# A change to a kernel

A Trainium2 kernel in Tile for eight cores. Each change is traced through the code before it is run; then its result is given, and at the end why.

## The inputs

From the reference program:

~~~python
kernel_name = 'mk_macaron_d1_jaxref_r4_257eb4'
_drawn_inputs = setup_float32
def setup_float32(seed: int=0):
    np.random.seed(seed)
    _w = jnp.asarray
    def _L0_attn_setup():
        import jax, jax.numpy as jnp
        import numpy as np
        MASK_VAL = -1000000000.0
        D_MODEL = 256
        N_HEADS = 16
        key = jax.random.key(0)
        ks = jax.random.split(key, 7)
        b, n, d = (2, 512, D_MODEL)
        def xavier(k, shape):
            fan_in, fan_out = (shape[1], shape[0])
            lim = float(np.sqrt(6.0 / (fan_in + fan_out)))
            return jax.random.uniform(k, shape, jnp.float32, -lim, lim)
        return {'x': jax.random.normal(ks[0], (b, n, d), jnp.float32), 'Wq': xavier(ks[1], (d, d)), 'bq': jnp.zeros((d,), jnp.float32), 'Wkv': xavier(ks[2], (2 * d, d)), 'bkv': jnp.zeros((2 * d,), jnp.float32), 'Wo': xavier(ks[3], (d, d)), 'bo': jnp.zeros((d,), jnp.float32)}
    _L0_attn_in = _L0_attn_setup()
    def _L0_ffn_setup():
        import jax, jax.numpy as jnp
        import numpy as np
        CAPACITY_FACTOR = 1.25
        key = jax.random.key(0)
        ks = jax.random.split(key, 6)
        B, S, H, E = (4, 1024, 256, 8)
        scale = 1.0 / np.sqrt(H)
        return {'tokens': jax.random.normal(ks[0], (B, S, H), dtype=jnp.float32), 'gate_w': jax.random.normal(ks[1], (E, H), dtype=jnp.float32) * scale, 'w1': jax.random.normal(ks[2], (E, H, H), dtype=jnp.float32) * scale, 'b1': jax.random.normal(ks[3], (E, H), dtype=jnp.float32) * 0.01, 'w2': jax.random.normal(ks[4], (E, H, H), dtype=jnp.float32) * scale, 'b2': jax.random.normal(ks[5], (E, H), dtype=jnp.float32) * 0.01}
    _L0_ffn_in = _L0_ffn_setup()
    _d = {'L0_attn_x': _L0_attn_in['x'], 'L0_attn_Wq': _L0_attn_in['Wq'], 'L0_attn_bq': _L0_attn_in['bq'], 'L0_attn_Wkv': _L0_attn_in['Wkv'], 'L0_attn_bkv': _L0_attn_in['bkv'], 'L0_attn_Wo': _L0_attn_in['Wo'], 'L0_attn_bo': _L0_attn_in['bo'], 'L0_ffn_gate_w': _L0_ffn_in['gate_w'], 'L0_ffn_w1': _L0_ffn_in['w1'], 'L0_ffn_b1': _L0_ffn_in['b1'], 'L0_ffn_w2': _L0_ffn_in['w2'], 'L0_ffn_b2': _L0_ffn_in['b2']}
    _x0 = _d['L0_attn_x']
    _d['L0_attn_x'] = jax.random.normal(jax.random.fold_in(jax.random.key(0), 1), (8, 1024, 256), dtype=_x0.dtype)
    del _x0
    return _d
def setup_float32(seed=0):
    import zlib
    import numpy as np
    out = dict(_drawn_inputs(seed))
    spreads = {'L0_attn_bq': (0.0, 0.8), 'L0_attn_bkv': (0.0, 0.1), 'L0_attn_bo': (0.0, 0.1)}
    factors = {}
    for name, (base, spread) in spreads.items():
        noise = np.random.default_rng([zlib.crc32(name.encode()), seed]).standard_normal(out[name].shape)
        drawn = base * np.exp(spread * noise) if base else spread * noise
        out[name] = jnp.asarray(drawn.astype(out[name].dtype))
    for name, factor in factors.items():
        out[name] = (out[name] * factor).astype(out[name].dtype)
    return out
def setup_inputs():
    return {k: jnp.asarray(v).astype(jnp.bfloat16) for k, v in setup_float32(0).items()}
~~~

## The kernel

This version passes the check below.

~~~python
from concourse import mybir, bass
from concourse.masks import make_identity
BF = mybir.dt.bfloat16
F32 = mybir.dt.float32
I32 = mybir.dt.int32
AF = mybir.ActivationFunctionType
ALU = mybir.AluOpType
AX = mybir.AxisListType
RANKS = [list(range(8))]
EPS = 1e-5
CAP = 1280.0
def input_shard_spec():
    return {"L0_attn_x": (("core_a", "core_b", "hbm"), None, None)}
class K:
    pass
CHUNKS = [[0], [1], [2, 3], [4, 5], [6, 7]]
CH = {t: (c, i) for c, ts in enumerate(CHUNKS) for i, t in enumerate(ts)}
def load_all(k):
    nc, c = k.nc, k.const
    ins = k.ins
    x = ins["L0_attn_x"]
    k.xs = [c.tile([128, len(ts), 256], BF, name=f"xs{i}") for i, ts in enumerate(CHUNKS)]
    k.wq = c.tile([128, 2, 256], BF, name="wq")
    k.wkv = c.tile([128, 4, 256], BF, name="wkv")
    k.wo = c.tile([128, 2, 256], BF, name="wo")
    k.gate = c.tile([8, 256], BF, name="gate")
    k.brow = c.tile([1, 4, 256], BF, name="brow")
    warm = c.tile([1, 2], F32, name="warm")
    nc.vector.memset(warm[:], 0.0)
    def ldx(i, eng):
        a, b = 128 * CHUNKS[i][0], 128 * CHUNKS[i][-1] + 128
        eng.dma_start(out=k.xs[i][:], in_=x[0, a:b, :].rearrange("(t p) d -> p t d", p=128))
    wkv = ins["L0_attn_Wkv"][:, :].rearrange("(o p) i -> p o i", p=128)
    ldx(0, nc.sync)
    nc.scalar.dma_start(out=k.wq[:], in_=ins["L0_attn_Wq"][:, :].rearrange("(o p) i -> p o i", p=128))
    nc.sync.dma_start(out=k.wkv[:, 0:2], in_=wkv[:, 0:2])
    k.bqkb = c.tile([128, 4], BF, name="bqkb")
    nc.scalar.dma_start(out=k.bqkb[:, 0:2], in_=ins["L0_attn_bq"][:].rearrange("(g p) -> p g", p=128))
    nc.scalar.dma_start(out=k.bqkb[:, 2:4], in_=ins["L0_attn_bkv"][0:256].rearrange("(g p) -> p g", p=128))
    nc.scalar.activation(warm[:], warm[:], AF.Exp)
    ldx(1, nc.sync)
    ldx(2, nc.sync)
    nc.sync.dma_start(out=k.wkv[:, 2:4], in_=wkv[:, 2:4])
def load_late(k, what):
    nc, ins = k.nc, k.ins
    if what in (3, 4):
        nc.vector.memset(k.xs[what][:, 0, 0:2], 0.0)
        a, b = 128 * CHUNKS[what][0], 128 * CHUNKS[what][-1] + 128
        nc.sync.dma_start(out=k.xs[what][:], in_=ins["L0_attn_x"][0, a:b, :].rearrange("(t p) d -> p t d", p=128))
        return
    nc.vector.memset(k.gate[:, 0:2], 0.0)
    nc.vector.memset(k.wo[:, 0, 0:2], 0.0)
    nc.vector.memset(k.brow[:, :, 0:2], 0.0)
    nc.sync.dma_start(out=k.gate[:], in_=ins["L0_ffn_gate_w"][:, :])
    nc.sync.dma_start(out=k.wo[:], in_=ins["L0_attn_Wo"][:, :].rearrange("(o p) i -> p o i", p=128))
    nc.sync.dma_start(out=k.brow[:, 2, :], in_=ins["L0_attn_bkv"][None, 256:512])
    nc.sync.dma_start(out=k.brow[:, 3, :], in_=ins["L0_attn_bo"][None, :])
def constants(k):
    nc, c = k.nc, k.const
    k.zer = c.tile([128, 512], BF, name="zer")
    nc.vector.memset(k.zer[:], 0.0)
    k.ident = c.tile([128, 128], BF, name="ident")
    make_identity(nc, k.ident[:])
    k.hsel = c.tile([128, 8], BF, name="hsel")
    nc.gpsimd.memset(k.hsel[:], 1.0)
    nc.gpsimd.affine_select(out=k.hsel[:], in_=k.hsel[:], compare_op=ALU.is_ge, fill=0.0, base=0, pattern=[[-16, 8]], channel_multiplier=1)
    nc.gpsimd.affine_select(out=k.hsel[:], in_=k.hsel[:], compare_op=ALU.is_ge, fill=0.0, base=15, pattern=[[16, 8]], channel_multiplier=-1)
    k.mhalf = c.tile([128, 2], F32, name="mhalf")
    nc.vector.memset(k.mhalf[:], -0.5)
    k.ones = c.tile([128, 128], BF, name="ones")
    nc.vector.memset(k.ones[:], 1.0)
    k.fail = c.tile([128, 1], BF, name="fail")
    nc.vector.memset(k.fail[:], 0.0)
    k.cm1 = c.tile([128, 8], F32, name="cm1")
    k.cm2 = c.tile([128, 8], F32, name="cm2")
    nc.vector.memset(k.cm1[:], 0.0)
    nc.vector.memset(k.cm2[:], 0.0)
    k.rstd = {}
    for i, ts in enumerate(CHUNKS):
        v = named(k, [128, len(ts), 24, 17], f"v{i}")
        nc.gpsimd.memset(v[:, :, :, 16], 1.0)
        vz = named(k, [128, len(ts), 8, 2, 17], f"vz{i}")
        nc.gpsimd.memset(vz[64:128, :, :, 0, :], 0.0)
        nc.gpsimd.memset(vz[0:64, :, :, 1, :], 0.0)
    k.l1s = c.tile([128, 8, 8], F32, name="l1s")
    for n, w in (("wqT", 256), ("wkT", 256), ("wvT", 256), ("woT", 264), ("wgl", 8)):
        setattr(k, n, c.tile([128, 2, w], BF, name=n))
def masks(k):
    nc, c = k.nc, k.const
    k.mask = c.tile([128, 192], BF, name="mask")
    nc.gpsimd.memset(k.mask[:], 1.0)
    for (p0, c0) in ((0, 0), (64, 0), (64, 64), (0, 128)):
        nc.gpsimd.affine_select(out=k.mask[p0:p0 + 64, c0:c0 + 64], in_=k.mask[p0:p0 + 64, c0:c0 + 64],
                                compare_op=ALU.is_ge, fill=0.0, base=0, pattern=[[1, 64]], channel_multiplier=-1)
def bias_cols(k):
    nc, c = k.nc, k.const
    k.bqk = c.tile([128, 4], F32, name="bqk")
    nc.gpsimd.tensor_copy(k.bqk[:], k.bqkb[:])
    k.hsel2 = c.tile([128, 8], BF, name="hsel2")
    nc.gpsimd.tensor_scalar(out=k.hsel2[:], in0=k.hsel[:], scalar1=10.25, scalar2=None, op0=ALU.mult)
def block_mask(k):
    nc, c = k.nc, k.const
    k.bm = c.tile([128, 8, 128], BF, name="bm")
    nc.vector.tensor_copy(k.bm[:], k.hsel[:].unsqueeze(2).to_broadcast([128, 8, 128]))
def named(k, shape, name):
    if name not in k.names:
        k.names[name] = k.const.tile(shape, BF, name=name)
    return k.names[name]
def psA(k, shape=(128, 512), dtype=F32):
    return k.pA.tile(list(shape), dtype, name="A", tag="A")
def psS(k, shape=(128, 2, 512), dtype=F32):
    return k.pS.tile(list(shape), dtype, name="S", tag="S")
def weights_qk(k, which):
    nc = k.nc
    src, dst = ((k.wq, k.wqT), (k.wkv, k.wkT))[which]
    ps = psA(k, (128, 1024), BF)
    for db in range(2):
        for ob in range(2):
            nc.tensor.transpose(ps[:, db * 256 + ob * 128: db * 256 + ob * 128 + 128], src[:, ob, db * 128:db * 128 + 128], k.ident[:])
    nc.scalar.copy(dst[:].rearrange("p d o -> p (d o)"), ps[:, 0:512])
def weights_v(k):
    nc = k.nc
    ps = psA(k, (128, 1024), BF)
    for db in range(2):
        for ob in range(2):
            nc.tensor.transpose(ps[:, db * 256 + ob * 128: db * 256 + ob * 128 + 128],
                                k.wkv[:, 2 + ob, db * 128:db * 128 + 128], k.ident[:])
    nc.scalar.copy(k.wvT[:], ps[:, 0:512].rearrange("p (d o) -> p d o", d=2))
def weights_rest(k):
    nc, c = k.nc, k.const
    gf = c.tile([8, 256], F32, name="gf")
    gm = c.tile([8, 1], F32, name="gm")
    nc.vector.tensor_reduce(out=gm[:], in_=k.gate[:], op=ALU.add, axis=AX.X)
    nc.vector.tensor_scalar(out=gm[:], in0=gm[:], scalar1=1.0 / 256.0, scalar2=None, op0=ALU.mult)
    nc.vector.tensor_scalar(out=gf[:], in0=k.gate[:], scalar1=gm[:, 0:1], scalar2=None, op0=ALU.subtract)
    ghl = c.tile([8, 2, 256], BF, name="ghl")
    nc.vector.tensor_copy(ghl[:, 0, :], gf[:])
    nc.vector.tensor_sub(ghl[:, 1, :], gf[:], ghl[:, 0, :])
    pg = psA(k, (128, 1024), BF)
    for i in range(2):
        for db in range(2):
            nc.tensor.transpose(pg[:, (i * 2 + db) * 8:(i * 2 + db) * 8 + 8], ghl[:, i, db * 128:db * 128 + 128], k.ident[0:8, 0:8])
    k.gT = c.tile([128, 2, 2, 8], BF, name="gT")
    nc.vector.tensor_copy(k.gT[:].rearrange("p a b e -> p (a b e)"), pg[:, 0:32])
def weights_out(k):
    nc, c = k.nc, k.const
    ps = psA(k, (128, 1024), BF)
    for fb in range(2):
        for ob in range(2):
            nc.tensor.transpose(ps[:, fb * 256 + ob * 128: fb * 256 + ob * 128 + 128],
                                k.wo[:, ob, fb * 128:fb * 128 + 128], k.ident[:])
    nc.vector.tensor_copy(k.woT[:, :, 0:256], ps[:, 0:512].rearrange("p (f o) -> p f o", f=2))
    pw = psA(k)
    for fb in range(2):
        n = 0
        for ob in range(2):
            for i in range(2):
                nc.tensor.matmul(pw[:, fb * 8:fb * 8 + 8], k.wo[:, ob, fb * 128:fb * 128 + 128], k.gT[:, i, ob, :],
                                 start=(n == 0), stop=(n == 3))
                n += 1
    for i in range(2):
        for b in range(2):
            nc.tensor.matmul(pw[:, 16 + i * 2 + b:17 + i * 2 + b], k.brow[:, 2 + i, b * 128:b * 128 + 128], k.ones[0:1, 0:1],
                             start=True, stop=True)
    wgf = c.tile([128, 2, 8], F32, name="wgf")
    bcol = c.tile([128, 4], BF, name="bcol")
    nc.vector.tensor_copy(wgf[:].rearrange("p a e -> p (a e)"), pw[:, 0:16])
    nc.vector.tensor_copy(bcol[:], pw[:, 16:20])
    nc.vector.tensor_copy(k.woT[:, :, 256:264], wgf[:])
    nc.vector.tensor_sub(k.wgl[:], wgf[:], k.woT[:, :, 256:264])
    pc = psA(k)
    nc.tensor.matmul(pc[0:1, 0:256], k.ones[0:1, 0:1], k.brow[:, 3, :], start=True, stop=False)
    nc.tensor.matmul(pc[0:1, 256:264], bcol[:, 2:3], k.gT[:, 0, 0, :], start=False, stop=False)
    nc.tensor.matmul(pc[0:1, 256:264], bcol[:, 3:4], k.gT[:, 0, 1, :], start=False, stop=False)
    nc.tensor.matmul(pc[0:1, 256:264], bcol[:, 2:3], k.gT[:, 1, 0, :], start=False, stop=False)
    nc.tensor.matmul(pc[0:1, 256:264], bcol[:, 3:4], k.gT[:, 1, 1, :], start=False, stop=False)
    for fb in range(2):
        nc.tensor.matmul(pc[0:1, 256:264], bcol[:, fb:fb + 1], k.wgl[:, fb, :], start=False, stop=False)
        nc.tensor.matmul(pc[0:1, 0:264], bcol[:, fb:fb + 1], k.woT[:, fb, :], start=False, stop=(fb == 1))
    cf = c.tile([1, 264], F32, name="cf")
    k.crow = c.tile([1, 2, 264], BF, name="crow")
    nc.vector.tensor_copy(cf[:], pc[0:1, 0:264])
    nc.vector.tensor_copy(k.crow[:, 0, :], cf[:])
    nc.vector.tensor_sub(k.crow[:, 1, :], cf[:], k.crow[:, 0, :])
    pb = psA(k)
    nc.tensor.matmul(pb[:, 0:264], k.ones[0:1, :], k.crow[:, 0, :], start=True, stop=False)
    nc.tensor.matmul(pb[:, 0:264], k.ones[0:1, :], k.crow[:, 1, :], start=False, stop=True)
    k.cb = c.tile([128, 264], F32, name="cb")
    nc.vector.tensor_copy(k.cb[:], pb[:, 0:264])
def ln_stats(k, c):
    nc, w = k.nc, k.work
    n = len(CHUNKS[c])
    xs = k.xs[c]
    t0 = CHUNKS[c][0]
    mv = k.const.tile([128, n, 2], F32, name=f"mv{c}")
    ve = k.const.tile([128, n], F32, name=f"ve{c}")
    for t in range(n):
        st = w.tile([128, 6], F32, name="st")
        nc.vector.bn_stats(out=st[:], in_=xs[:, t, :])
        nc.vector.bn_aggr(out=mv[:, t, :], in_=st[:])
    nc.vector.tensor_scalar(out=ve[:], in0=mv[:, :, 1], scalar1=EPS, scalar2=None, op0=ALU.add)
    rstd = k.const.tile([128, n], F32, name=f"rstd{c}")
    k.rstd[c] = rstd
    nc.gpsimd.tensor_tensor(out=rstd[:], in0=ve[:], in1=k.mhalf[:, 0:n], op=ALU.pow)
    k.mv[c], k.ve[c] = mv, ve
def ln_apply(k, c):
    nc = k.nc
    n = len(CHUNKS[c])
    t0 = CHUNKS[c][0]
    xs, mv = k.xs[c], k.mv[c]
    xn = k.const.tile([128, n, 256], BF, name=f"xn{c}")
    for t in range(n):
        nc.vector.tensor_scalar(out=xn[:, t, :], in0=xs[:, t, :], scalar1=mv[:, t, 0:1], scalar2=k.rstd[c][:, t:t + 1],
                                op0=ALU.subtract, op1=ALU.mult)
    k.xn[c] = xn
def xn_transpose(k, c, px):
    nc = k.nc
    n = len(CHUNKS[c])
    xn = k.xn[c]
    for t in range(n):
        for db in range(2):
            nc.tensor.transpose(px[:, db * 128 * n + t * 128:db * 128 * n + t * 128 + 128], xn[:, t, db * 128:db * 128 + 128], k.ident[:])
    xT = k.const.tile([128, 2, 128 * n], BF, name=f"xT{c}")
    nc.vector.tensor_copy(xT[:], px[:, 0:256 * n].rearrange("p (d n) -> p d n", d=2))
    k.xT[c] = xT
def qk_mm(k, c, which, ps):
    nc = k.nc
    m = 128 * len(CHUNKS[c])
    wT = (k.wqT, k.wkT)[which]
    for g in range(2):
        for db in range(2):
            nc.tensor.matmul(ps[:, g * m:g * m + m], wT[:, db, 128 * g:128 * g + 128], k.xT[c][:, db, :], start=(db == 0), stop=(db == 1))
def qk_evac(k, c, which, ps, act=False):
    nc = k.nc
    m = 128 * len(CHUNKS[c])
    dst = named(k, [128, 2, m], f"{'qk'[which]}T{c}")
    (k.qT, k.kT)[which][c] = dst
    if act:
        for g in range(2):
            nc.scalar.activation(dst[:, g, :], ps[:, g * m:g * m + m], AF.Identity, bias=k.bqk[:, 2 * which + g:2 * which + g + 1])
    else:
        nc.vector.tensor_tensor(out=dst[:], in0=ps[:, 0:2 * m].rearrange("p (g n) -> p g n", g=2),
                                in1=k.bqk[:, 2 * which:2 * which + 2].unsqueeze(2).to_broadcast([128, 2, m]), op=ALU.add)
def qk_part(k, c, which, ps, act=False):
    qk_mm(k, c, which, ps)
    qk_evac(k, c, which, ps, act)
def make_qb(k, c, mask):
    nc = k.nc
    for i, t in enumerate(CHUNKS[c]):
        qb = named(k, [128, 2, 8, 128], f"qB{t}")
        for g in range(2):
            nc.vector.tensor_tensor(out=qb[:, g], in0=k.qT[c][:, g, 128 * i:128 * i + 128].unsqueeze(1).to_broadcast([128, 8, 128]),
                                    in1=mask[:], op=ALU.mult)
        k.qB[t] = qb
def v_proj(k, c, act=False):
    nc = k.nc
    n = len(CHUNKS[c])
    xT = k.xT[c]
    v = named(k, [128, n, 24, 17], f"v{c}")
    k.v[c] = v
    wodd = k.wvT[:].rearrange("p d (q s j) -> p d q s j", s=2, j=16)
    for t in range(n):
        ps = psA(k)
        for db in range(2):
            nc.tensor.matmul(ps[:, 0:256], xT[:, db, t * 128:t * 128 + 128], k.wvT[:, db, :], start=(db == 0), stop=(db == 1))
        for half in range(2):
            src = t * 128 + 64 * (1 - half)
            for db in range(2):
                nc.tensor.matmul(ps[64 * half:64 * half + 64, 256:384], xT[:, db, src:src + 64], wodd[:, db, :, 1, :],
                                 start=(db == 0), stop=(db == 1))
        if act:
            nc.scalar.copy(v[:, t, :, 0:16], ps[:, 0:384].rearrange("p (h j) -> p h j", j=16))
        else:
            nc.vector.tensor_copy(v[:, t, :, 0:16], ps[:, 0:384].rearrange("p (h j) -> p h j", j=16))
    vz = named(k, [128, n, 8, 2, 17], f"vz{c}")
    k.vz[c] = vz
    nc.gpsimd.tensor_copy(vz[0:64, :, :, 0, :], v[0:64, :, 0:16:2, :])
    nc.gpsimd.tensor_copy(vz[64:128, :, :, 1, :], v[64:128, :, 16:24, :])
def gate1(k, c):
    nc, w = k.nc, k.work
    xT = k.xT[c]
    ps = psA(k)
    ts = CHUNKS[c]
    std = w.tile([128, 2], F32, name="std")
    nc.vector.tensor_mul(std[:, 0:len(ts)], k.ve[c][:], k.rstd[c][:])
    for t in range(len(ts)):
        m = 0
        for db in range(2):
            for i in range(2):
                nc.tensor.matmul(ps[:, 8 * t:8 * t + 8], xT[:, db, t * 128:t * 128 + 128], k.gT[:, i, db, :],
                                 start=(m == 0), stop=(m == 3))
                m += 1
    lg = w.tile([128, 2, 8], F32, name="lg")
    nc.vector.tensor_copy(lg[:, 0:len(ts)].rearrange("p t e -> p (t e)"), ps[:, 0:8 * len(ts)])
    for t in range(len(ts)):
        m8 = w.tile([128, 8], F32, name="m8")
        nc.vector.max(out=m8[:], in_=lg[:, t, :])
        nc.vector.scalar_tensor_tensor(out=k.cm1[:], in0=lg[:, t, :], scalar=m8[:, 1:2], in1=k.cm1[:], op0=ALU.is_ge, op1=ALU.add)
        nc.vector.tensor_scalar(out=k.l1s[:, ts[t], :], in0=lg[:, t, :], scalar1=std[:, t:t + 1], scalar2=None, op0=ALU.mult)
def keep_warm(k, n):
    for _ in range(n):
        k.nc.tensor.matmul(k.warm[:, 0, :], k.zer[:, 0:128], k.zer[:], start=True, stop=True)
def make_sets():
    sets = []
    for t in range(8):
        sets += [(t, "full", g, kt) for kt in range(t) for g in range(2)]
        sets += [(t, "diag", g, t) for g in range(2)]
    return sets
def emit_scores(k, *a):
    return scores_exp(k, *a, scores_mm(k, *a))
def scores_mm(k, t, kind, g, kt):
    nc = k.nc
    S = psS(k)
    c, i = CH[kt]
    ks = k.kT[c][:, g, 128 * i:128 * i + 128]
    if kind == "full":
        for b in range(2):
            nc.tensor.matmul(S[:, b, :], ks, k.qB[t][:, g, 4 * b:4 * b + 4].rearrange("p h n -> p (h n)"), start=True, stop=True)
        return S
    for step in range(4):
        for b in range(2):
            qv = k.qB[t][:, g, 4 * b:4 * b + 4].rearrange("p (a s) n -> p a s n", s=2)
            Sv = S[:, b, 0:384].rearrange("p (a n) -> p a n", a=2)
            if step == 0:
                nc.tensor.matmul(Sv[0:64, :, 0:128], ks[:, 0:64], qv[:, :, 0, :], start=True, stop=True)
            elif step == 1:
                nc.tensor.matmul(Sv[64:128, :, 64:128], ks[:, 64:128], qv[:, :, 0, 64:128], start=True, stop=True)
            elif step == 2:
                nc.tensor.matmul(Sv[0:64, :, 128:192], ks[:, 64:128], qv[:, :, 1, 64:128], start=True, stop=True)
            else:
                o = Sv[64:128].rearrange("p a (b n) -> p a b n", b=3)[:, :, 0:3:2, :]
                nc.tensor.matmul(o, ks[:, 0:64], qv[:, :, 1, :].rearrange("p a (b n) -> p a b n", b=2), start=True, stop=True)
    return S
def scores_exp(k, t, kind, g, kt, S):
    nc = k.nc
    P = k.pp.tile([128, 2, 512], BF, name="P", tag="P")
    if kind == "full":
        nc.scalar.activation(P[:], S[:], AF.Exp, scale=k.scale[CH[t][0]])
        return P
    nc.scalar.activation(P[:, :, 0:384], S[:, :, 0:384], AF.Exp, scale=k.scale[CH[t][0]])
    pv = P[:, :, 0:384].rearrange("p b (c n) -> p b c n", c=2)
    eng = nc.vector if t in (0, 1, 7) else nc.gpsimd
    eng.tensor_tensor(out=pv, in0=pv, in1=k.mask[:].unsqueeze(1).unsqueeze(1).to_broadcast([128, 2, 2, 192]), op=ALU.mult)
    return P
def get_acc(k, t):
    if t not in k.acc:
        a = psA(k)
        k.acc[t] = a
        k.nc.tensor.matmul(a[:, 0:272], k.zer[:, 0:128], k.zer[:, 0:272], start=True, stop=False, skip_group_check=True)
    return k.acc[t]
def emit_pv(k, t, kind, g, kt, P):
    nc = k.nc
    acc = get_acc(k, t)
    c, i = CH[kt]
    v = k.v[c][:, i]
    def mm(out, lhsT, rhs):
        nc.tensor.matmul(out, lhsT, rhs, start=False, stop=False, skip_group_check=True)
    if kind == "full":
        for j in range(8):
            h = 8 * g + j
            mm(acc[:, 17 * h:17 * h + 17], P[:, j // 4, 128 * (j % 4):128 * (j % 4) + 128], v[:, h, :])
    else:
        for j in range(4):
            q = 4 * g + j
            o = 192 * (j % 2)
            b = j // 2
            mm(acc[0:64, 34 * q:34 * q + 34], P[:, b, o:o + 64], k.vz[c][:, i, q].rearrange("p s j -> p (s j)"))
            mm(acc[64:128, 34 * q:34 * q + 17], P[:, b, o + 64:o + 128], v[:, 2 * q, :])
            mm(acc[64:128, 34 * q + 17:34 * q + 34], P[:, b, o + 128:o + 192], v[:, 16 + q, :])
def finish_norm(k, t, acc=None):
    nc, w = k.nc, k.work
    if acc is None:
        acc = k.acc.pop(t)
    av = acc[:, 0:272].rearrange("p (h j) -> p h j", h=16)
    rs = w.tile([128, 16], F32, name="rs")
    nc.vector.reciprocal(rs[:], av[:, :, 16])
    on = named(k, [128, 256], f"on{t}")
    nc.vector.tensor_tensor(out=on[:].rearrange("p (h j) -> p h j", h=16), in0=av[:, :, 0:16],
                            in1=rs[:].unsqueeze(2).to_broadcast([128, 16, 16]), op=ALU.mult)
    k.on[t] = on
def norm_mm(k, c, sq):
    nc = k.nc
    n = len(CHUNKS[c])
    ps = psA(k)
    for i in range(n):
        for which in range(2):
            for g in range(2):
                o = 32 * i + 16 * which + 8 * g
                nc.tensor.matmul(ps[:, o:o + 8], sq[:, which, g, 128 * i:128 * i + 128], (k.hsel, k.hsel2)[which][:], start=True, stop=True)
    return ps
def norm_finish(k, c, ps):
    nc, w = k.nc, k.work
    n = len(CHUNKS[c])
    mx = w.tile([128, 1], F32, name="mx")
    nc.vector.tensor_reduce(out=mx[:], in_=ps[:, 0:32 * n], op=ALU.max, axis=AX.X)
    nc.vector.scalar_tensor_tensor(out=k.fail[:], in0=mx[:], scalar=1024.0, in1=k.fail[:], op0=ALU.is_gt, op1=ALU.max)
    nc.tensor.matmul(ps[:, 64:65], k.ones[:], k.fail[:], start=True, stop=True)
    s = k.const.tile([128, 1], F32, name=f"scale{c}")
    nc.vector.tensor_scalar(out=s[:], in0=ps[:, 64:65], scalar1=0.0, scalar2=0.25 if c < 2 else 1.0, op0=ALU.is_le, op1=ALU.mult)
    if c < 2:
        k.scale[c] = s[:, 0:1]
    else:
        k.scale[c] = 0.25
        bmf = k.const.tile([128, 8, 128], BF, name="bmf", tag="bmf")
        nc.vector.tensor_scalar(out=bmf[:], in0=k.bm[:], scalar1=s[:, 0:1], scalar2=None, op0=ALU.mult)
        make_qb(k, c, bmf)
def norm_check(k, c, sq):
    norm_finish(k, c, norm_mm(k, c, sq))
def squares(k, c, eng):
    nc = k.nc
    sq = k.work.tile([128, 2, 2, 128 * len(CHUNKS[c])], BF, name="sq")
    for which, src in enumerate((k.qT[c], k.kT[c])):
        if eng == "act":
            nc.scalar.activation(sq[:, which], src[:], AF.Square)
        else:
            nc.gpsimd.tensor_tensor(out=sq[:, which], in0=src[:], in1=src[:], op=ALU.mult)
    return sq
def flag_exchange(k):
    nc, w, cc = k.nc, k.work, k.cc
    cat = w.tile([128, 16], BF, name="cat")
    nc.vector.scalar_tensor_tensor(out=cat[:, 0:8], in0=k.fail[:].to_broadcast([128, 8]), scalar=-32768.0, in1=k.cm1[:],
                                   op0=ALU.mult, op1=ALU.add)
    nc.vector.tensor_copy(cat[:, 8:16], k.cm2[:])
    ps = psA(k)
    nc.tensor.matmul(ps[:, 0:16], k.ones[:], cat[:], start=True, stop=True)
    mine = w.tile([128, 16], F32, name="mine")
    nc.vector.tensor_copy(mine[:], ps[:, 0:16])
    inc = cc.remote_dma_broadcast_einops(k.call[:], mine[:], remote_sem=cc.sems[8], repeat="R p f -> S p R f")
    cc.wait_inc(cc.sems[8], inc, acquire=[k.call[:]])
def flag_value(k):
    nc, w = k.nc, k.work
    k.tot = k.const.tile([1, 16], F32, name="tot")
    k.le = k.const.tile([1, 2, 8], I32, name="le")
    k.fi = k.const.tile([1, 4], I32, name="fi")
    nc.vector.tensor_reduce(out=k.tot[:], in_=k.call[0:1].rearrange("p r e -> p e r"), op=ALU.add, axis=AX.X)
    nc.vector.tensor_scalar(out=k.le[:].rearrange("p a e -> p (a e)"), in0=k.tot[:], scalar1=CAP, scalar2=None, op0=ALU.is_le)
    nc.vector.tensor_reduce(out=k.fi[:, 0:1], in_=k.le[:].rearrange("p a e -> p (a e)"), op=ALU.max, axis=AX.X)
    nc.vector.tensor_reduce(out=k.fi[:, 1:2], in_=k.le[:, 0, :], op=ALU.max, axis=AX.X)
    return nc.values_load(k.fi[0:1, 0:1], min_val=0, max_val=1)
def slow_path(k):
    nc, tc, ins = k.nc, k.tc, k.ins
    with tc.sbuf_pool(name="sc", bufs=1) as sc, tc.sbuf_pool(name="sw", bufs=2) as sw:
        k.sc, k.sw = sc, sw
        k.identf = sc.tile([128, 128], F32, name="identf")
        nc.vector.tensor_copy(k.identf[:], k.ident[:])
        k.negm = sc.tile([128, 128], F32, name="negm")
        nc.gpsimd.memset(k.negm[:], 0.0)
        nc.gpsimd.affine_select(out=k.negm[:], in_=k.negm[:], compare_op=ALU.is_ge, fill=-4e9, base=0, pattern=[[-1, 128]],
                                channel_multiplier=1)
        slow_weights(k)
        x0 = sc.tile([128, 8, 256], F32, name="x0")
        for t in range(8):
            nc.vector.tensor_copy(x0[:, t, :], k.xo[t][:, 0:256])
        hard = nc.values_load(k.fi[0:1, 1:2], min_val=0, max_val=1)
        with tc.If(hard > 0):
            for t in range(8):
                c, i = CH[t]
                nc.vector.tensor_copy(x0[:, t, :], k.xs[c][:, i, :])
            slow_moe(k, x0, 0)
            slow_attention(k, x0)
        slow_moe(k, x0, 1)
        xf = sc.tile([128, 8 * 256], BF, name="xf")
        nc.vector.tensor_copy(xf[:], x0[:].rearrange("p t d -> p (t d)"))
        with tc.collective(replica_groups=RANKS, shared_outs=[b[:] for b in k.ball], sems=8) as cc:
            for t in range(8):
                ball = k.ball[t]
                inc = cc.remote_dma_broadcast_einops(ball[:], xf[:, 256 * t:256 * t + 256], remote_sem=cc.sems[t],
                                                     repeat="R p f -> S p R f")
                cc.wait_inc(cc.sems[t], inc, acquire=[ball[:]])
                nc.sync.dma_start(out=k.out[:, t * 128:t * 128 + 128, :].rearrange("r p d -> p r d"), in_=ball[:])
def slow_weights(k):
    nc, sc, sw, ins = k.nc, k.sc, k.sw, k.ins
    pg = psA(k, (128, 1024), BF)
    for db in range(2):
        nc.tensor.transpose(pg[:, 8 * db:8 * db + 8], k.gate[:, db * 128:db * 128 + 128], k.ident[0:8, 0:8])
    k.gTf = sc.tile([128, 2, 8], F32, name="gTf")
    nc.vector.tensor_copy(k.gTf[:].rearrange("p a e -> p (a e)"), pg[:, 0:16])
    b1 = sc.tile([8, 256], BF, name="b1")
    nc.sync.dma_start(out=b1[:], in_=ins["L0_ffn_b1"][:, :])
    pb = psA(k, (128, 1024), BF)
    for fb in range(2):
        nc.tensor.transpose(pb[:, 8 * fb:8 * fb + 8], b1[:, fb * 128:fb * 128 + 128], k.ident[0:8, 0:8])
    k.b1T = sc.tile([128, 2, 8], F32, name="b1T")
    nc.vector.tensor_copy(k.b1T[:].rearrange("p a e -> p (a e)"), pb[:, 0:16])
def expert_weights(k, e):
    nc, sw = k.nc, k.sw
    wT = sw.tile([128, 2, 2, 256], BF, name="wT")
    for layer, name in enumerate(("L0_ffn_w1", "L0_ffn_w2")):
        raw = sw.tile([128, 2, 256], BF, name="raw")
        nc.sync.dma_start(out=raw[:], in_=k.ins[name][e].rearrange("(o p) i -> p o i", p=128))
        ps = psA(k, (128, 1024), BF)
        for ib in range(2):
            for ob in range(2):
                nc.tensor.transpose(ps[:, ib * 256 + ob * 128:ib * 256 + ob * 128 + 128], raw[:, ob, ib * 128:ib * 128 + 128], k.ident[:])
        nc.vector.tensor_copy(wT[:, layer], ps[:, 0:512].rearrange("p (i o) -> p i o", i=2))
    return wT
def slow_ln(k, x, name, f32):
    nc, sc, sw = k.nc, k.sc, k.sw
    xTb = sc.tile([128, 2, 1024], BF, name=f"xTb{name}", tag="xTb")
    xTf = sc.tile([128, 2, 1024], F32, name="xTf", tag="xTf") if f32 else None
    for t in range(8):
        st = sw.tile([128, 6], F32, name="sst")
        mv = sw.tile([128, 2], F32, name="smv")
        rs = sw.tile([128, 2], F32, name="srs")
        xn = sw.tile([128, 256], F32, name="sxn")
        nc.vector.bn_stats(out=st[:], in_=x[:, t, :])
        nc.vector.bn_aggr(out=mv[:], in_=st[:])
        nc.vector.tensor_scalar(out=rs[:, 0:1], in0=mv[:, 1:2], scalar1=EPS, scalar2=None, op0=ALU.add)
        nc.gpsimd.tensor_tensor(out=rs[:, 1:2], in0=rs[:, 0:1], in1=k.mhalf[:, 0:1], op=ALU.pow)
        nc.vector.tensor_scalar(out=xn[:], in0=x[:, t, :], scalar1=mv[:, 0:1], scalar2=rs[:, 1:2], op0=ALU.subtract, op1=ALU.mult)
        ps = psA(k)
        for db in range(2):
            nc.tensor.transpose(ps[:, db * 128:db * 128 + 128], xn[:, db * 128:db * 128 + 128], k.identf[:])
        src = ps[:, 0:256].rearrange("p (d n) -> p d n", d=2)
        nc.vector.tensor_copy(xTb[:, :, t * 128:t * 128 + 128], src)
        if f32:
            nc.vector.tensor_copy(xTf[:, :, t * 128:t * 128 + 128], src)
    return xTb, xTf
def slow_moe(k, x, layer):
    nc, tc, sc, sw = k.nc, k.tc, k.sc, k.sw
    xTb, xTf = slow_ln(k, x, f"m{layer}", True)
    pr = sc.tile([128, 8, 8], F32, name=f"pr{layer}")
    cm = sc.tile([128, 8], F32, name=f"scm{layer}")
    nc.vector.memset(cm[:], 0.0)
    for t in range(8):
        ps = psA(k)
        for db in range(2):
            nc.tensor.matmul(ps[:, 0:8], xTf[:, db, t * 128:t * 128 + 128], k.gTf[:, db, :], start=(db == 0), stop=(db == 1))
        lg = sw.tile([128, 8], F32, name="slg")
        m8 = sw.tile([128, 8], F32, name="sm8")
        ex = sw.tile([128, 8], F32, name="sex")
        s = sw.tile([128, 4], F32, name="ssum")
        nc.vector.tensor_copy(lg[:], ps[:, 0:8])
        nc.vector.max(out=m8[:], in_=lg[:])
        nc.vector.tensor_scalar(out=s[:, 0:1], in0=m8[:, 0:1], scalar1=-1.0, scalar2=None, op0=ALU.mult)
        nc.scalar.activation(ex[:], lg[:], AF.Exp, bias=s[:, 0:1])
        nc.vector.tensor_reduce(out=s[:, 1:2], in_=ex[:], op=ALU.add, axis=AX.X)
        nc.vector.reciprocal(s[:, 2:3], s[:, 1:2])
        nc.vector.tensor_scalar(out=s[:, 3:4], in0=s[:, 2:3], scalar1=0.5, scalar2=None, op0=ALU.mult)
        top = sw.tile([128, 8], F32, name="stop")
        nc.vector.tensor_scalar(out=top[:], in0=lg[:], scalar1=m8[:, 1:2], scalar2=None, op0=ALU.is_ge)
        nc.vector.tensor_add(cm[:], cm[:], top[:])
        nc.vector.scalar_tensor_tensor(out=pr[:, t, :], in0=ex[:], scalar=s[:, 3:4], in1=top[:], op0=ALU.mult, op1=ALU.mult)
    cb = sw.tile([128, 8], BF, name="scb")
    nc.vector.tensor_copy(cb[:], cm[:])
    ps = psA(k)
    nc.tensor.matmul(ps[:, 0:8], k.ones[:], cb[:], start=True, stop=True)
    mine = sc.tile([128, 8], F32, name=f"mine{layer}")
    every = sc.tile([128, 8, 8], F32, name=f"every{layer}")
    nc.vector.tensor_copy(mine[:], ps[:, 0:8])
    with tc.collective(replica_groups=RANKS, shared_outs=[every[:]], sems=1) as cc:
        inc = cc.remote_dma_broadcast_einops(every[:], mine[:], remote_sem=cc.sems[0], repeat="R p f -> S p R f")
        cc.wait_inc(cc.sems[0], inc, acquire=[every[:]])
    keep = sc.tile([128, 8], F32, name=f"keep{layer}")
    nc.vector.tensor_reduce(out=keep[:], in_=every[:].rearrange("p r e -> p e r"), op=ALU.add, axis=AX.X)
    nc.vector.tensor_scalar(out=keep[:], in0=keep[:], scalar1=CAP, scalar2=None, op0=ALU.is_le)
    nc.vector.tensor_tensor(out=pr[:], in0=pr[:], in1=keep[:].unsqueeze(1).to_broadcast([128, 8, 8]), op=ALU.mult)
    kept = sc.tile([1, 8], I32, name=f"kept{layer}")
    nc.vector.tensor_copy(kept[:], keep[0:1, :])
    for e in range(8):
        on = nc.values_load(kept[0:1, e:e + 1], min_val=0, max_val=1)
        with tc.If(on > 0):
            slow_expert(k, x, xTb, pr, e)
def slow_expert(k, x, xTb, pr, e):
    nc, sw = k.nc, k.sw
    wT = expert_weights(k, e)
    b2 = sw.tile([1, 256], BF, name="b2")
    nc.sync.dma_start(out=b2[:], in_=k.ins["L0_ffn_b2"][e:e + 1, :])
    for half in range(2):
        hT = sw.tile([128, 2, 512], BF, name="hT")
        for fb in range(2):
            ps = psA(k)
            for db in range(2):
                nc.tensor.matmul(ps[:], wT[:, 0, db, fb * 128:fb * 128 + 128], xTb[:, db, half * 512:half * 512 + 512],
                                 start=(db == 0), stop=(db == 1))
            hb = sw.tile([128, 512], F32, name="hb")
            u = sw.tile([128, 512], F32, name="hu")
            nc.vector.tensor_scalar(out=hb[:], in0=ps[:], scalar1=k.b1T[:, fb, e:e + 1], scalar2=None, op0=ALU.add)
            nc.vector.tensor_scalar(out=u[:], in0=hb[:], scalar1=-1.0, scalar2=80.0, op0=ALU.mult, op1=ALU.min)
            nc.scalar.activation(u[:], u[:], AF.Exp)
            nc.vector.tensor_scalar(out=u[:], in0=u[:], scalar1=1.0, scalar2=None, op0=ALU.add)
            nc.vector.reciprocal(u[:], u[:])
            nc.vector.tensor_tensor(out=hT[:, fb, :], in0=hb[:], in1=u[:], op=ALU.mult)
        for i in range(4):
            t = 4 * half + i
            ps = psA(k)
            nc.tensor.matmul(ps[:, 0:256], k.ones[0:1, :], b2[:], start=True, stop=False)
            for fb in range(2):
                nc.tensor.matmul(ps[:, 0:256], hT[:, fb, i * 128:i * 128 + 128], wT[:, 1, fb, :], start=False, stop=(fb == 1))
            nc.vector.scalar_tensor_tensor(out=x[:, t, :], in0=ps[:, 0:256], scalar=pr[:, t, e:e + 1], in1=x[:, t, :],
                                           op0=ALU.mult, op1=ALU.add)
def slow_attention(k, x):
    nc, sc, sw = k.nc, k.sc, k.sw
    xTb, _ = slow_ln(k, x, "a", False)
    for c, ts in enumerate(CHUNKS):
        k.xT[c] = xTb[:, :, 128 * ts[0]:128 * ts[-1] + 128]
        qk_part(k, c, 0, psA(k))
        qk_part(k, c, 1, psA(k))
        make_qb(k, c, k.bm)
        v_proj(k, c)
    for t in range(8):
        acc = psA(k)
        n = 128 * t + 128
        for h in range(16):
            g, j = h // 8, h % 8
            S = psS(k)[:].rearrange("p b n -> p (b n)")
            for c, ts in enumerate(CHUNKS):
                if ts[0] > t:
                    break
                a, b = 128 * ts[0], 128 * min(ts[-1], t) + 128
                nc.tensor.matmul(S[:, a:b], k.qB[t][:, g, j, :], k.kT[c][:, g, 0:b - a], start=True, stop=True)
            sb = sw.tile([128, 1024], F32, name="sb")
            if t:
                nc.vector.tensor_copy(sb[:, 0:n - 128], S[:, 0:n - 128])
            nc.vector.tensor_tensor(out=sb[:, n - 128:n], in0=S[:, n - 128:n], in1=k.negm[:], op=ALU.add)
            m = sw.tile([128, 2], F32, name="smax")
            nc.vector.tensor_reduce(out=m[:, 0:1], in_=sb[:, 0:n], op=ALU.max, axis=AX.X)
            nc.vector.tensor_scalar(out=m[:, 1:2], in0=m[:, 0:1], scalar1=-0.25, scalar2=None, op0=ALU.mult)
            P = sw.tile([128, 1024], BF, name="sP")
            nc.scalar.activation(P[:, 0:n], sb[:, 0:n], AF.Exp, bias=m[:, 1:2], scale=0.25)
            pt = psA(k, (128, 1024), BF)
            for kt in range(t + 1):
                nc.tensor.transpose(pt[:, kt * 128:kt * 128 + 128], P[:, kt * 128:kt * 128 + 128], k.ident[:])
            pT = sw.tile([128, 1024], BF, name="sPT")
            nc.vector.tensor_copy(pT[:, 0:n], pt[:, 0:n])
            for kt in range(t + 1):
                c, i = CH[kt]
                nc.tensor.matmul(acc[:, 17 * h:17 * h + 17], pT[:, kt * 128:kt * 128 + 128], k.v[c][:, i, h, :],
                                 start=(kt == 0), stop=(kt == t))
        finish_norm(k, t, acc)
        finish_T(k, t)
        oT = k.oT.pop(t)
        pj = psA(k)
        for fb in range(2):
            nc.tensor.matmul(pj[:, 0:256], oT[:, fb, :], k.woT[:, fb, 0:256], start=(fb == 0), stop=(fb == 1))
        nc.vector.tensor_tensor(out=x[:, t, :], in0=pj[:, 0:256], in1=x[:, t, :], op=ALU.add)
        nc.vector.tensor_tensor(out=x[:, t, :], in0=k.cb[:, 0:256], in1=x[:, t, :], op=ALU.add)
def residual(k, t):
    c, i = CH[t]
    k.xcb[t] = k.work.tile([128, 256], F32, name="xcb")
    k.nc.gpsimd.tensor_tensor(out=k.xcb[t][:], in0=k.xs[c][:, i, :], in1=k.cb[:, 0:256], op=ALU.add)
    k.nc.gpsimd.tensor_tensor(out=k.l1s[:, t, :], in0=k.l1s[:, t, :], in1=k.cb[:, 256:264], op=ALU.add)
def finish_T(k, t):
    nc, w = k.nc, k.work
    of = k.on.pop(t)
    pt = psA(k, (128, 1024), BF)
    for fb in range(2):
        nc.tensor.transpose(pt[:, fb * 128:fb * 128 + 128], of[:, fb * 128:fb * 128 + 128], k.ident[:])
    oT = w.tile([128, 2, 128], BF, name="oT")
    nc.vector.tensor_copy(oT[:].rearrange("p a n -> p (a n)"), pt[:, 0:256])
    k.oT[t] = oT
def finish_out(k, t):
    nc, w = k.nc, k.work
    oT = k.oT.pop(t)
    pj = psA(k)
    nc.tensor.matmul(pj[:, 0:264], oT[:, 0, :], k.woT[:, 0, :], start=True, stop=False)
    for fb in range(2):
        nc.tensor.matmul(pj[:, 256:264], oT[:, fb, :], k.wgl[:, fb, :], start=False, stop=False, skip_group_check=True)
    nc.tensor.matmul(pj[:, 0:264], oT[:, 1, :], k.woT[:, 1, :], start=False, stop=True)
    xo = k.const.tile([128, 256], BF, name=f"xo{t}")
    nc.vector.tensor_tensor(out=xo[:], in0=pj[:, 0:256], in1=k.xcb[t][:], op=ALU.add)
    ball = k.ball[t]
    k.xo[t] = xo
    cc = k.cc
    inc = cc.remote_dma_broadcast_einops(ball[:], xo[:], remote_sem=cc.sems[t], repeat="R p f -> S p R f")
    cc.wait_inc(cc.sems[t], inc, acquire=[ball[:]])
    nc.sync.dma_start(out=k.out[:, t * 128:t * 128 + 128, :].rearrange("r p d -> p r d"), in_=ball[:])
    lg = w.tile([128, 8], F32, name="lg2")
    nc.vector.tensor_tensor(out=lg[:], in0=pj[:, 256:264], in1=k.l1s[:, t, :], op=ALU.add)
    m8 = w.tile([128, 8], F32, name="m8")
    nc.vector.max(out=m8[:], in_=lg[:])
    nc.vector.scalar_tensor_tensor(out=k.cm2[:], in0=lg[:], scalar=m8[:, 1:2], in1=k.cm2[:], op0=ALU.is_ge, op1=ALU.add)
    if t == 7:
        flag_exchange(k)
def attention(k):
    sets = make_sets()
    jobs = {}
    def at(i, f, *a, **kw):
        jobs.setdefault(i, []).append(lambda: f(*a, **kw))
    def project(c):
        ln_apply(k, c)
        xn_transpose(k, c, psA(k, (128, 1024), BF))
        qk_part(k, c, 0, psA(k))
        qk_part(k, c, 1, psA(k))
        norm_check(k, c, squares(k, c, "pool"))
    at(2, v_proj, k, 2)
    at(3, ln_stats, k, 3)
    at(5, project, 3)
    at(8, v_proj, k, 3)
    at(9, weights_rest, k)
    at(10, weights_out, k)
    at(12, ln_stats, k, 4)
    at(14, project, 4)
    at(16, v_proj, k, 4)
    for c in range(5):
        at(15 + 2 * c, gate1, k, c)
    LAG = 3
    for t in range(8):
        end = (t + 1) * (t + 2) - 1 + LAG
        out = max(end, 16 + 4 * t)
        at(end, finish_norm, k, t)
        at(out, residual, k, t)
        at(out, finish_T, k, t)
        at(out + 1, finish_out, k, t)
    pend = k.pend
    i = 0
    while i < len(sets) or any(j >= i for j in jobs):
        if i < len(sets):
            if i not in pend:
                pend[i] = emit_scores(k, *sets[i])
        if i - LAG in pend:
            emit_pv(k, *sets[i - LAG], pend.pop(i - LAG))
        for f in jobs.get(i, ()):
            f()
        i += 1
def kernel(tc, ins, outs):
    nc = tc.nc
    k = K()
    k.nc, k.tc, k.ins, k.out = nc, tc, ins, outs[0]
    k.names, k.xo, k.mv, k.vz = {}, {}, {}, {}
    k.qB, k.kT, k.acc, k.xT, k.xn, k.ve, k.v, k.on, k.oT, k.qT, k.scale, k.xcb = [{} for _ in range(12)]
    ET = mybir.EngineType
    with tc.sbuf_pool(name="const", bufs=1) as k.const, tc.sbuf_pool(name="work", bufs=3) as k.work, \
            tc.psum_pool(name="pS", bufs=3) as k.pS, tc.psum_pool(name="pA", bufs=2) as k.pA:
        load_all(k)
        k.ball = [k.const.tile([128, 8, 256], BF, name=f"ball{t}") for t in range(8)]
        k.call = k.const.tile([128, 8, 16], F32, name="call")
        with tc.sbuf_pool(name="pp", bufs=8) as k.pp, \
                tc.collective(replica_groups=RANKS, shared_outs=[b[:] for b in k.ball] + [k.call[:]], sems=9) as k.cc:
            sets = make_sets()
            k.pend = {}
            with tc.manual_schedule(engines={ET.PE, ET.Activation, ET.DVE, ET.Pool}):
                constants(k)
                A = lambda: psA(k, (128, 1024), BF)
                emit = lambda i: k.pend.__setitem__(i, emit_scores(k, *sets[i]))
                k.warm = psS(k)
                keep_warm(k, 5)
                ln_stats(k, 0)
                ln_stats(k, 1)
                weights_qk(k, 0)
                weights_qk(k, 1)
                bias_cols(k)
                keep_warm(k, 2)
                masks(k)
                ln_apply(k, 0)
                block_mask(k)
                xn_transpose(k, 0, A())
                keep_warm(k, 1)
                q0, k0 = psA(k), psS(k)[:, 0, :]
                qk_mm(k, 0, 0, q0)
                qk_mm(k, 0, 1, k0)
                ln_apply(k, 1)
                qk_evac(k, 0, 0, q0)
                qk_evac(k, 0, 1, k0, act=True)
                xn_transpose(k, 1, A())
                make_qb(k, 0, k.bm)
                weights_v(k)
                sq0 = squares(k, 0, "act")
                q1, k1 = psS(k)[:, 0, :], psA(k)
                qk_mm(k, 1, 0, q1)
                qk_mm(k, 1, 1, k1)
                n0 = norm_mm(k, 0, sq0)
                qk_evac(k, 1, 1, k1, act=True)
                S0 = scores_mm(k, *sets[0])
                qk_evac(k, 1, 0, q1)
                ln_stats(k, 2)
                norm_finish(k, 0, n0)
                make_qb(k, 1, k.bm)
                ln_apply(k, 2)
                sq1 = squares(k, 1, "act")
                k.pend[0] = scores_exp(k, *sets[0], S0)
                emit(1)
                n1 = norm_mm(k, 1, sq1)
                norm_finish(k, 1, n1)
                xn_transpose(k, 2, A())
                emit(2)
                keep_warm(k, 1)
                emit(3)
                q2, k2 = psA(k), psA(k)
                qk_mm(k, 2, 0, q2)
                qk_mm(k, 2, 1, k2)
                qk_evac(k, 2, 0, q2, act=True)
                qk_evac(k, 2, 1, k2, act=True)
                emit(4)
                sq2 = squares(k, 2, "act")
                v_proj(k, 0)
                n2 = norm_mm(k, 2, sq2)
                emit(5)
                load_late(k, 3)
                v_proj(k, 1)
                norm_finish(k, 2, n2)
                load_late(k, 4)
                load_late(k, "rest")
            attention(k)
            flag = flag_value(k)
        with tc.If(flag > 0):
            slow_path(k)
~~~

## The check

Each version is built for the chip and then run in the instruction-level simulator with its race detector on. The run must end, and the outputs must be finite and agree with the reference within bounds. A version can fail by a data race, a semaphore race, a deadlock, NaN or inf, wrong values, a read of memory that it has not written, or a refusal by the build. The simulator fills memory that was never written with NaN and refuses most reads of bytes that still belong to an earlier tile. Tile gives a tile its slot at its first write; tiles of one tag take their slots in the order in which the code first writes them, while other ready work may be reordered; a deadlock over slots is found when the kernel is built.

## Change 1, to the kernel above

~~~diff
--- before.py
+++ after.py
@@ -108,6 +108,8 @@
     return k.names[name]
 def psA(k, shape=(128, 512), dtype=F32):
     return k.pA.tile(list(shape), dtype, name="A", tag="A")
+def psC(k):
+    return k.pC.tile([128, 512], F32, name="C", tag="C")
 def psS(k, shape=(128, 2, 512), dtype=F32):
     return k.pS.tile(list(shape), dtype, name="S", tag="S")
 def weights_qk(k, which):
@@ -339,12 +341,11 @@
         return P
     nc.scalar.activation(P[:, :, 0:384], S[:, :, 0:384], AF.Exp, scale=k.scale[CH[t][0]])
     pv = P[:, :, 0:384].rearrange("p b (c n) -> p b c n", c=2)
-    eng = nc.vector if t in (0, 1, 7) else nc.gpsimd
-    eng.tensor_tensor(out=pv, in0=pv, in1=k.mask[:].unsqueeze(1).unsqueeze(1).to_broadcast([128, 2, 2, 192]), op=ALU.mult)
+    nc.vector.tensor_tensor(out=pv, in0=pv, in1=k.mask[:].unsqueeze(1).unsqueeze(1).to_broadcast([128, 2, 2, 192]), op=ALU.mult)
     return P
 def get_acc(k, t):
     if t not in k.acc:
-        a = psA(k)
+        a = psC(k)
         k.acc[t] = a
         k.nc.tensor.matmul(a[:, 0:272], k.zer[:, 0:128], k.zer[:, 0:272], start=True, stop=False, skip_group_check=True)
     return k.acc[t]
@@ -413,7 +414,7 @@
         if eng == "act":
             nc.scalar.activation(sq[:, which], src[:], AF.Square)
         else:
-            nc.gpsimd.tensor_tensor(out=sq[:, which], in0=src[:], in1=src[:], op=ALU.mult)
+            nc.vector.tensor_tensor(out=sq[:, which], in0=src[:], in1=src[:], op=ALU.mult)
     return sq
 def flag_exchange(k):
     nc, w, cc = k.nc, k.work, k.cc
@@ -599,7 +600,7 @@
         make_qb(k, c, k.bm)
         v_proj(k, c)
     for t in range(8):
-        acc = psA(k)
+        acc = psC(k)
         n = 128 * t + 128
         for h in range(16):
             g, j = h // 8, h % 8
@@ -682,7 +683,7 @@
         xn_transpose(k, c, psA(k, (128, 1024), BF))
         qk_part(k, c, 0, psA(k))
         qk_part(k, c, 1, psA(k))
-        norm_check(k, c, squares(k, c, "pool"))
+        norm_check(k, c, squares(k, c, "dve"))
     at(2, v_proj, k, 2)
     at(3, ln_stats, k, 3)
     at(5, project, 3)
@@ -721,7 +722,8 @@
     k.qB, k.kT, k.acc, k.xT, k.xn, k.ve, k.v, k.on, k.oT, k.qT, k.scale, k.xcb = [{} for _ in range(12)]
     ET = mybir.EngineType
     with tc.sbuf_pool(name="const", bufs=1) as k.const, tc.sbuf_pool(name="work", bufs=3) as k.work, \
-            tc.psum_pool(name="pS", bufs=3) as k.pS, tc.psum_pool(name="pA", bufs=2) as k.pA:
+            tc.psum_pool(name="pS", bufs=3) as k.pS, tc.psum_pool(name="pA", bufs=1) as k.pA, \
+            tc.psum_pool(name="pC", bufs=1) as k.pC:
         load_all(k)
         k.ball = [k.const.tile([128, 8, 256], BF, name=f"ball{t}") for t in range(8)]
         k.call = k.const.tile([128, 8, 16], F32, name="call")
~~~

### Trace

1. The hunks, in the diff's order.
 - `psC(k)` is new: a [128, 512] F32 tile, tag "C", from `k.pC`.
 - `scores_exp`: the mask multiply on P goes to `nc.vector` for every t.
 - `get_acc`: the accumulator tile comes from `psC`.
 - `squares`: the non-"act" branch runs on `nc.vector`.
 - `slow_attention`: its `acc` comes from `psC`.
 - `project`: passes "dve" instead of "pool".
 - `kernel`: pool pA goes from `bufs=2` to `bufs=1`, and pool pC is added with `bufs=1`.

2. PSUM space. An S tile is 2*512*4 = 4096 bytes, two banks, and three of them take 6 banks. An A tile is 2 KiB (512 F32 or 1024 BF), one bank. A C tile is one bank. 6 + 1 + 1 = 8 banks, which is all that the Trainium skill's PSUM page gives. The total equals that of the old layout (6 + 2), so space is no obstacle.

3. Operands of the moved instructions. The mask multiply reads and writes P in SBUF and reads `k.mask` in SBUF, with all partitions starting at 0. It already ran on the vector engine for t = 0, 1 and 7, with the same shapes. `squares` reads `qT`/`kT` and writes `sq`, all BF in SBUF at partition 0. "dve" is not "act", so it takes the else branch. Both are legal.

4. The accumulator in C. Could acc(t+1) need the only slot while acc(t) is held? `finish_norm` of t runs at `end = (t+1)*(t+2) - 1 + LAG`. For t=0, end = 4. `emit_pv` for set 1 (the last of t=0) runs at i = 4, ahead of the jobs; set 2 (t=1) comes at i = 5. For t=3, end = 22, and set 20 comes at i = 23. For t=7, end = 74 and nothing follows. Each accumulator's last read (by `on` in `finish_norm`) is therefore emitted before the next zeroing matmul, and one slot serves. In `slow_attention` `finish_norm(k, t, acc)` ends each trip likewise.

5. The A users inside `attention` now share one slot. Transposes, the two `qk_part` calls, `norm_check`, `gate1`, `v_proj`, `finish_T`, `finish_out` and `flag_exchange` each emit their last read before the next A tile's first write. In `finish_out` at t = 7, `lg` reads `pj` ahead of `flag_exchange`. In `weights_out`, the chain ps, pw, pc, pb is copied out in turn. None of these overlap.

6. The A users in the `manual_schedule` block, where PE, Activation, DVE and Pool keep the written order. Up to `weights_v` each tile is written and evacuated in turn: weights_qk twice, xn_transpose 0, q0, xn_transpose 1, weights_v.

7. k1 and n0: `qk_mm(k, 1, 1, k1)`, then `n0 = norm_mm(k, 0, sq0)`, and only then `qk_evac(k, 1, 1, k1, act=True)`. Does n0's first matmul hang? It waits on PE for k1's release. The one reader of k1 is on ACT, behind `squares(k, 0, "act")`, and needs only matmuls that PE has already passed. ACT proceeds, the slot is freed and PE resumes: a stall, with no cycle.

8. n0 itself: PE order is norm_mm, S0's matmuls, then the `ps[:, 64:65]` matmul of `norm_finish(k, 0, n0)`. S0 is in pS: warm holds one slot, q1 another, and k0's is free after its ACT evacuation. The next A tile, n1, is written after `norm_finish(k, 0, n0)`. xn_transpose 2 comes after `norm_finish(k, 1, n1)`.

9. q2 and k2: both are A tiles, and `qk_mm(k, 2, 1, k2)` precedes q2's evacuation in the text. PE waits for ACT's two activations on q2, which sit behind the exps of sets 2 and 3; those sets' matmuls precede q2's on PE. This too is a stall without a cycle.

10. The tail of the block, in order: `v_proj(k, 0)`, `n2 = norm_mm(k, 2, sq2)`, `emit(5)`, `load_late(k, 3)`, `v_proj(k, 1)`, `norm_finish(k, 2, n2)`. `v_proj(k, 0)` takes the slot after k2's evacuation, and its own copy on the vector engine frees it. n2 then takes the slot: `norm_mm` writes columns 0 to 63, for two tiles (n = 2, 32 columns each).

11. Who releases n2? Its remaining accessors are all in `norm_finish(k, 2, n2)`: the max `tensor_reduce` over `ps[:, 0:32 * n]`, the matmul `nc.tensor.matmul(ps[:, 64:65], k.ones[:], k.fail[:], ...)`, and the read of `ps[:, 64:65]` into `s`. One of the three is a PE instruction.

12. What does `v_proj(k, 1)` need? `ps = psA(k)` is a new A tile, and its first write is the PE matmul to `ps[:, 0:256]`. With one slot this write waits until n2 is released. The release waits for n2's PE matmul into column 64 and the vector read behind it. In the written PE order that matmul comes after all of `v_proj(k, 1)`'s matmuls.

13. Can another order dissolve it? PE is in the engine set of `tc.manual_schedule`, so the column-64 matmul cannot move ahead of `v_proj(k, 1)`. DVE is pinned too: the copy of v1 precedes the max reduce on that queue, and it waits for v1's matmuls. The cycle is v_proj 1's first matmul, release of n2, column-64 matmul, v_proj 1's first matmul. It differs from steps 7 and 9, where the release lay wholly on another engine that could advance. Before the diff, two A slots let n2 and v1's tile live together, and no accumulator was live yet (the first `get_acc` is at i = 3 in `attention`). Moving the accumulator out does not free a slot here.

14. Weighing. Space, operands and the accumulator's lifetime all close. Steps 7 and 9 cost time only. Steps 10 to 13 give a cycle over the only A slot that depends on no timing. The forecast is a deadlock over slots, found when the kernel is built, before any value is computed.

Verdict before the run: it deadlocks (chance of passing: 4 in 100).

### Result

The version deadlocked.

~~~text
concourse.bass_interp.DeadlockException: Deadlock detected!
Tile A_453 (needed by I-454, InstMatmult from kernel.py::267) is waiting for a slot of tag 'A' (without tag= or offset=, a tile's tag is its name) of pool 'pA' (bufs=1); all of that tag's slots are held by A_430.
Tile C_680 (needed by I-681, InstMatmult from kernel.py::350) is waiting for a slot of tag 'C' (without tag= or offset=, a tile's tag is its name) of pool 'pC' (bufs=1); all of that tag's slots are held by C_546.
Tile std_1110 (needed by I-1111, InstTensorTensor from kernel.py::287) is waiting for a slot of tag 'std' (without tag= or offset=, a tile's tag is its name) of pool 'work' (bufs=3); all of that tag's slots are held by std_1051, std_918, std_983.
If the tiles on a line above must be live at the same time, raise bufs= for their tag or give some of them another tag.
Core 0, ins I-455, InstMatmult from kernel.py::267 deadlocked waiting for instruction I-454, InstMatmult from kernel.py::267 to start in instruction I-455
Core 0, ins I-456, InstMatmult from kernel.py::271 deadlocked waiting for instruction I-455, InstMatmult from kernel.py::267 to start in instruction I-456
Core 0, ins I-457, InstMatmult from kernel.py::271 deadlocked waiting for instruction I-456, InstMatmult from kernel.py::271 to start in instruction I-457
Core 0, ins I-457, InstMatmult from kernel.py::271 deadlocked waiting for instruction I-455, InstMatmult from kernel.py::267 to start in instruction I-457
Core 0, ins I-458, InstMatmult from kernel.py::271 deadlocked waiting for instruction I-457, InstMatmult from kernel.py::271 to start in instruction I-458
Core 0, ins I-460, InstTensorCopy from kernel.py::276 deadlocked waiting for instruction I-457, InstMatmult from kernels/tile_ow
~~~

## Trying a fix

Steps 10 to 13 found it: A_430 is `n2`, A_453 is the tile of `v_proj(k, 1)`, whose first write is I-454. The waits for C_680 and std_1110 likely only follow. The repair tried here finishes with `n2` before `v_proj(k, 1)` while keeping pA at `bufs=1`.

~~~diff
--- before.py
+++ after.py
@@ -790,6 +790,6 @@
                 emit(5)
                 load_late(k, 3)
+                norm_finish(k, 2, n2)
                 v_proj(k, 1)
-                norm_finish(k, 2, n2)
                 load_late(k, 4)
                 load_late(k, "rest")
~~~

The column-64 matmul and the vector reads of `n2` now precede the first write of `v_proj(k, 1)` on their queues, so the only A slot is released first. `norm_finish(k, 2, n2)` needs nothing from `v_proj(k, 1)`, and its masked queries read finished tiles. PSUM stays at 8 banks. The risk is a second slot cycle in `attention` or `slow_path`, but their A tiles are used in turn and each C tile is read before the next. Chance of passing: 93 in 100.

The patched version passed the check.

The run confirms that the new order leaves no cycle over slots and that nothing else fails the check; the patched version was not run on a chip. The C and std waits, called likely followers, are gone without a change of their own. The patch cures the fault and keeps all of change 1, whose hunks no run tested alone. Against the kernel before change 1 an overlap is gone: PE can no longer run `v_proj(k, 1)` while `n2` is live. The single A slot alone already rules that out. Of the accessors named before the run, only the column-64 matmul shares a queue with the first write of `v_proj(k, 1)`; on DVE the reads of `n2` now precede that call's copy into `v`.

## Why change 1 failed

The rule comes from the code and the message: a slot of a tag is released only after the tile's last accessor, and under `tc.manual_schedule` PE and DVE keep the written order. With one slot, an accessor written behind the next tile's first write on the same engine closes a cycle. Before the change, the second "A" slot protected the same written order.

On a chip. The build stops while the instructions are being ordered, so no program exists and nothing reaches a chip.

The trace in hindsight. Steps 10 to 13 decided it, with the right pair of tiles and the right cycle. The patched version passes with pA and pC at one slot each, which also bears out steps 2 to 5 on space, the C slot and the later "A" users, and steps 7 and 9, which call the waits at k1 and q2 stalls.

To carry over. When a pool is cut to one slot under a pinned order, check for each tile of the tag that all its accessors, later matmuls into it included, are written before the next tile's first write, or stand on another engine that can advance without it.
